# PSUM bank rotation and PE issue order in the last ten attention steps

A Trainium2 kernel in raw Bass, reviewed for correctness before it was run.

## The reference

~~~python
import numpy as np
import jax
import jax.numpy as jnp
def _softmax(x, axis=-1):
    return jax.nn.softmax(x, axis=axis)
def _gelu(x):
    return jax.nn.gelu(x, approximate=True)
def _silu(x):
    return jax.nn.silu(x)
def _sigmoid(x):
    return jax.nn.sigmoid(x)
def _layernorm(x, axis=-1, eps=1e-05):
    m = jnp.mean(x, axis=axis, keepdims=True)
    v = jnp.var(x, axis=axis, keepdims=True)
    return (x - m) / jnp.sqrt(v + eps)
def _scatter_add(tgt, idx, src, axis=0):
    return tgt.at[idx].add(src)
def _segment_sum(src, seg, n):
    return jax.ops.segment_sum(src, seg, n)
kernel_name = 'mk_hybrid_d1_jaxref_r8_90fca9'
def setup_inputs(seed: int=0):
    np.random.seed(seed)
    _w = jnp.asarray
    def _L0_attn_a_setup():
        import jax, jax.numpy as jnp
        import numpy as np
        D_MODEL = 128
        OMEGA_DIM = 64
        VQ_CODES = 32
        VQ_DIM = 64
        N_PARAMS = OMEGA_DIM * (OMEGA_DIM - 1) // 2
        TRIU_R, TRIU_C = np.triu_indices(OMEGA_DIM, k=1)
        RMS_EPS = 1e-06
        NORM_EPS = 1e-12
        def _normalize(v):
            n = jnp.linalg.norm(v, axis=-1, keepdims=True)
            return v / jnp.maximum(n, NORM_EPS)
        def _rmsnorm(x, w):
            ms = jnp.mean(x * x, axis=-1, keepdims=True)
            return x * jax.lax.rsqrt(ms + RMS_EPS) * w
        key = jax.random.key(seed)
        ks = jax.random.split(key, 12)
        B, L = (16, 512)
        s = 0.02
        return {'x': jax.random.normal(ks[0], (B, L, D_MODEL), jnp.float32), 'omega_proj_w': jax.random.normal(ks[1], (N_PARAMS, D_MODEL), jnp.float32) * s, 'omega_proj_b': jnp.zeros((N_PARAMS,), jnp.float32), 'omega_out_w': jax.random.normal(ks[2], (D_MODEL, OMEGA_DIM), jnp.float32) * s, 'omega_out_b': jnp.zeros((D_MODEL,), jnp.float32), 'vq_proj_in_w': jax.random.normal(ks[3], (VQ_DIM, D_MODEL), jnp.float32) * s, 'vq_proj_in_b': jnp.zeros((VQ_DIM,), jnp.float32), 'vq_proj_out_w': jax.random.normal(ks[4], (D_MODEL, VQ_DIM), jnp.float32) * s, 'vq_proj_out_b': jnp.zeros((D_MODEL,), jnp.float32), 'codebook': jax.random.normal(ks[5], (VQ_CODES, VQ_DIM), jnp.float32), 'omega_mix': jnp.float32(0.1), 'vq_mix': jnp.float32(0.05), 'norm_w': jnp.ones((D_MODEL,), jnp.float32)}
    _L0_attn_a_in = _L0_attn_a_setup()
    def _L0_attn_b_setup():
        import jax, jax.numpy as jnp
        import numpy as np
        E = 128
        H = 16
        D = E // H
        def _mha(x, Wq, bq, Wk, bk, Wv, bv, Wo, bo):
            q = jnp.einsum('bse,hde->bhsd', x, Wq) + bq[None, :, None, :]
            k = jnp.einsum('bse,hde->bhsd', x, Wk) + bk[None, :, None, :]
            v = jnp.einsum('bse,hde->bhsd', x, Wv) + bv[None, :, None, :]
            scores = jnp.einsum('bhsd,bhtd->bhst', q, k) / jnp.sqrt(jnp.asarray(D, x.dtype))
            w = jax.nn.softmax(scores, axis=-1)
            o = jnp.einsum('bhst,bhtd->bhsd', w, v)
            B, _, S, _ = o.shape
            o = jnp.transpose(o, (0, 2, 1, 3)).reshape(B, S, H * D)
            return o @ Wo.T + bo
        key = jax.random.key(seed)
        ks = jax.random.split(key, 9)
        s = 0.02
        return {'hidden_state': jax.random.normal(ks[0], (4, 128, E), jnp.float32), 'Wq': jax.random.normal(ks[1], (H, D, E), jnp.float32) * s, 'bq': jax.random.normal(ks[2], (H, D), jnp.float32) * s, 'Wk': jax.random.normal(ks[3], (H, D, E), jnp.float32) * s, 'bk': jax.random.normal(ks[4], (H, D), jnp.float32) * s, 'Wv': jax.random.normal(ks[5], (H, D, E), jnp.float32) * s, 'bv': jax.random.normal(ks[6], (H, D), jnp.float32) * s, 'Wo': jax.random.normal(ks[7], (E, E), jnp.float32) * s, 'bo': jax.random.normal(ks[8], (E,), jnp.float32) * s}
    _L0_attn_b_in = _L0_attn_b_setup()
    def _L0_ffn_setup():
        import jax, jax.numpy as jnp
        import numpy as np
        B, T, D, E, H, K = (4, 256, 128, 8, 256, 2)
        key = jax.random.key(seed)
        k0, k1, k2, k3 = jax.random.split(key, 4)
        x = jax.random.normal(k0, (B, T, D), dtype=jnp.float32)
        router_w = jax.random.normal(k1, (E, D), dtype=jnp.float32) * D ** (-0.5)
        w1 = jax.random.normal(k2, (E, D, H), dtype=jnp.float32) * D ** (-0.5)
        w2 = jax.random.normal(k3, (E, H, D), dtype=jnp.float32) * H ** (-0.5)
        return {'x': x, 'router_w': router_w, 'w1': w1, 'w2': w2}
    _L0_ffn_in = _L0_ffn_setup()
    _d = {'L0_attn_a_x': _L0_attn_a_in['x'], 'L0_attn_a_omega_proj_w': _L0_attn_a_in['omega_proj_w'], 'L0_attn_a_omega_proj_b': _L0_attn_a_in['omega_proj_b'], 'L0_attn_a_omega_out_w': _L0_attn_a_in['omega_out_w'], 'L0_attn_a_omega_out_b': _L0_attn_a_in['omega_out_b'], 'L0_attn_a_vq_proj_in_w': _L0_attn_a_in['vq_proj_in_w'], 'L0_attn_a_vq_proj_in_b': _L0_attn_a_in['vq_proj_in_b'], 'L0_attn_a_vq_proj_out_w': _L0_attn_a_in['vq_proj_out_w'], 'L0_attn_a_vq_proj_out_b': _L0_attn_a_in['vq_proj_out_b'], 'L0_attn_a_codebook': _L0_attn_a_in['codebook'], 'L0_attn_a_omega_mix': _L0_attn_a_in['omega_mix'], 'L0_attn_a_vq_mix': _L0_attn_a_in['vq_mix'], 'L0_attn_a_norm_w': _L0_attn_a_in['norm_w'], 'L0_attn_b_Wq': _L0_attn_b_in['Wq'], 'L0_attn_b_bq': _L0_attn_b_in['bq'], 'L0_attn_b_Wk': _L0_attn_b_in['Wk'], 'L0_attn_b_bk': _L0_attn_b_in['bk'], 'L0_attn_b_Wv': _L0_attn_b_in['Wv'], 'L0_attn_b_bv': _L0_attn_b_in['bv'], 'L0_attn_b_Wo': _L0_attn_b_in['Wo'], 'L0_attn_b_bo': _L0_attn_b_in['bo'], 'L0_ffn_router_w': _L0_ffn_in['router_w'], 'L0_ffn_w1': _L0_ffn_in['w1'], 'L0_ffn_w2': _L0_ffn_in['w2']}
    _x0 = _d['L0_attn_a_x']
    _d['L0_attn_a_x'] = jax.random.normal(jax.random.fold_in(jax.random.key(seed), 1), (4, 1024, 128), dtype=_x0.dtype)
    del _x0
    return _d
def reference(L0_attn_a_x, L0_attn_a_omega_proj_w, L0_attn_a_omega_proj_b, L0_attn_a_omega_out_w, L0_attn_a_omega_out_b, L0_attn_a_vq_proj_in_w, L0_attn_a_vq_proj_in_b, L0_attn_a_vq_proj_out_w, L0_attn_a_vq_proj_out_b, L0_attn_a_codebook, L0_attn_a_omega_mix, L0_attn_a_vq_mix, L0_attn_a_norm_w, L0_attn_b_Wq, L0_attn_b_bq, L0_attn_b_Wk, L0_attn_b_bk, L0_attn_b_Wv, L0_attn_b_bv, L0_attn_b_Wo, L0_attn_b_bo, L0_ffn_router_w, L0_ffn_w1, L0_ffn_w2):
    def _L0_attn_a_ref(x, omega_proj_w, omega_proj_b, omega_out_w, omega_out_b, vq_proj_in_w, vq_proj_in_b, vq_proj_out_w, vq_proj_out_b, codebook, omega_mix, vq_mix, norm_w):
        import jax, jax.numpy as jnp
        import numpy as np
        D_MODEL = 128
        OMEGA_DIM = 64
        VQ_CODES = 32
        VQ_DIM = 64
        N_PARAMS = OMEGA_DIM * (OMEGA_DIM - 1) // 2
        TRIU_R, TRIU_C = np.triu_indices(OMEGA_DIM, k=1)
        RMS_EPS = 1e-06
        NORM_EPS = 1e-12
        def _normalize(v):
            n = jnp.linalg.norm(v, axis=-1, keepdims=True)
            return v / jnp.maximum(n, NORM_EPS)
        def _rmsnorm(x, w):
            ms = jnp.mean(x * x, axis=-1, keepdims=True)
            return x * jax.lax.rsqrt(ms + RMS_EPS) * w
        B = x.shape[0]
        residual = x
        h_mean = jnp.mean(x, axis=1)
        params = h_mean @ omega_proj_w.T + omega_proj_b
        omega = jnp.zeros((B, OMEGA_DIM, OMEGA_DIM), x.dtype).at[:, TRIU_R, TRIU_C].set(params)
        omega = omega - jnp.swapaxes(omega, -1, -2)
        I = jnp.eye(OMEGA_DIM, dtype=x.dtype)
        omega2 = jnp.einsum('bij,bjk->bik', omega, omega)
        omega3 = jnp.einsum('bij,bjk->bik', omega2, omega)
        G = I + omega + 0.5 * omega2 + 1.0 / 6.0 * omega3
        x_head = x[:, :, :OMEGA_DIM]
        x_rotated = jnp.einsum('bld,bde->ble', x_head, G)
        lie_out = x_rotated @ omega_out_w.T + omega_out_b
        vq_input = h_mean @ vq_proj_in_w.T + vq_proj_in_b
        scores = _normalize(vq_input) @ _normalize(codebook).T
        vq_idx = jnp.argmax(scores, axis=-1)
        vq_code = codebook[vq_idx]
        vq_out = vq_input + jax.lax.stop_gradient(vq_code - vq_input)
        vq_contribution = (vq_out @ vq_proj_out_w.T + vq_proj_out_b)[:, None, :]
        out = residual + omega_mix * lie_out + vq_mix * vq_contribution
        return _rmsnorm(out, norm_w)
    def _L0_attn_b_ref(hidden_state, Wq, bq, Wk, bk, Wv, bv, Wo, bo):
        import jax, jax.numpy as jnp
        import numpy as np
        E = 128
        H = 16
        D = E // H
        def _mha(x, Wq, bq, Wk, bk, Wv, bv, Wo, bo):
            q = jnp.einsum('bse,hde->bhsd', x, Wq) + bq[None, :, None, :]
            k = jnp.einsum('bse,hde->bhsd', x, Wk) + bk[None, :, None, :]
            v = jnp.einsum('bse,hde->bhsd', x, Wv) + bv[None, :, None, :]
            scores = jnp.einsum('bhsd,bhtd->bhst', q, k) / jnp.sqrt(jnp.asarray(D, x.dtype))
            w = jax.nn.softmax(scores, axis=-1)
            o = jnp.einsum('bhst,bhtd->bhsd', w, v)
            B, _, S, _ = o.shape
            o = jnp.transpose(o, (0, 2, 1, 3)).reshape(B, S, H * D)
            return o @ Wo.T + bo
        return _mha(hidden_state, Wq, bq, Wk, bk, Wv, bv, Wo, bo)
    def _L0_ffn_ref(x, router_w, w1, w2):
        import jax, jax.numpy as jnp
        import numpy as np
        B, T, D, E, H, K = (4, 256, 128, 8, 256, 2)
        Bb, Tt, Dd = x.shape
        N = Bb * Tt
        logits = jnp.einsum('btd,ed->bte', x, router_w)
        top_vals, top_idx = jax.lax.top_k(logits, K)
        top_w = jax.nn.softmax(top_vals, axis=-1)
        xf = x.reshape(N, Dd)
        h = jnp.einsum('nd,edh->enh', xf, w1)
        h = jnp.square(jax.nn.relu(h))
        y = jnp.einsum('enh,ehd->end', h, w2)
        idx_f = top_idx.reshape(N, K)
        w_f = top_w.reshape(N, K)
        y_sel = y[idx_f, jnp.arange(N)[:, None]]
        out = jnp.einsum('nk,nkd->nd', w_f, y_sel)
        return out.reshape(Bb, Tt, Dd)
    x = L0_attn_a_x
    x = x + _L0_attn_a_ref(_layernorm(x, axis=-1), L0_attn_a_omega_proj_w, L0_attn_a_omega_proj_b, L0_attn_a_omega_out_w, L0_attn_a_omega_out_b, L0_attn_a_vq_proj_in_w, L0_attn_a_vq_proj_in_b, L0_attn_a_vq_proj_out_w, L0_attn_a_vq_proj_out_b, L0_attn_a_codebook, L0_attn_a_omega_mix, L0_attn_a_vq_mix, L0_attn_a_norm_w)
    x = x + _L0_ffn_ref(_layernorm(x, axis=-1), L0_ffn_router_w, L0_ffn_w1, L0_ffn_w2)
    x = x + _L0_attn_b_ref(_layernorm(x, axis=-1), L0_attn_b_Wq, L0_attn_b_bq, L0_attn_b_Wk, L0_attn_b_bk, L0_attn_b_Wv, L0_attn_b_bv, L0_attn_b_Wo, L0_attn_b_bo)
    x = x + _L0_ffn_ref(_layernorm(x, axis=-1), L0_ffn_router_w, L0_ffn_w1, L0_ffn_w2)
    return x
_drawn_inputs = setup_inputs
def setup_inputs(seed=0):
    import zlib
    import numpy as np
    out = dict(_drawn_inputs(seed))
    spreads = {'L0_attn_a_omega_proj_b': (0.0, 0.1),
     'L0_attn_a_omega_out_b': (0.0, 0.287),
     'L0_attn_a_vq_proj_in_b': (0.0, 0.1),
     'L0_attn_a_vq_proj_out_b': (0.0, 0.341),
     'L0_attn_a_norm_w': (1.0, 0.2)}
    factors = {'L0_attn_a_omega_proj_w': 6.003,
     'L0_attn_a_vq_proj_in_w': 8.0,
     'L0_attn_b_Wq': 8.0,
     'L0_attn_b_bq': 8.0,
     'L0_attn_b_Wk': 8.0,
     'L0_attn_b_bk': 8.0,
     'L0_attn_b_Wv': 5.589,
     'L0_attn_b_bv': 5.163,
     'L0_attn_b_Wo': 4.748}
    for name, (base, spread) in spreads.items():
        noise = np.random.default_rng([zlib.crc32(name.encode()), seed]).standard_normal(out[name].shape)
        drawn = base * np.exp(spread * noise) if base else spread * noise
        out[name] = jnp.asarray(drawn.astype(out[name].dtype))
    for name, factor in factors.items():
        out[name] = (out[name] * factor).astype(out[name].dtype)
    return out
~~~

## The kernel before

This version passed the check below.

Parts that the change does not touch are left out, as marked.

~~~python
from contextlib import ExitStack
import concourse.bass as bass
from concourse import mybir
ALU = mybir.AluOpType
ACT = mybir.ActivationFunctionType
AX = mybir.AxisListType
F32 = mybir.dt.float32
F32R = mybir.dt.float32r
I32 = mybir.dt.int32
U32 = mybir.dt.uint32
SP, PE = mybir.EngineType.SP, mybir.EngineType.PE
P = 128
B, L, D = 4, 1024, 128
TPB = L // P
BLK = 512
NBLK = B * L // BLK
TPK = BLK // P
LNA = 4
RMS_GROUPS = ((0, 2), (2, 2), (4, 2), (6, 2))
OD = 64
VD, VC = 64, 32
E, HID = 8, 256
CH = HID // P
H, DH = 16, 8
HG = 4
NG = H // HG
RB = 32
STEPS = 2 * TPB
BSTEPS = NG * STEPS
LN_EPS, RMS_EPS, NORM_EPS = 1e-5, 1e-6, 1e-12
RSQRT_MAGIC = 1597463007.0
OMEGA_HALF = OD * OD // 2
C_ID, C_NMQ, C_NMK, C_IOTA, C_ONE, C_END = 0, 128, 129, 130, 162, 163
def ds(start, n):
    return bass.ds(start, n)
class Chain:
    def __init__(self, eng, sem):
        self.eng, self.sem, self.n = eng, sem, 0
    def __call__(self, ins):
        self.n += 1
        ins.then_inc(self.sem, 1)
        self.eng.wait_ge(self.sem, self.n)
LN_BLOCKS = (NBLK, 0, NBLK)
SEND = 2 * TPB
RT = (2 * L + E * (P - 1)) // P
TG = 4
RGROUPS = -(-RT // TG)
PAIRS = -(-RT // 2)
GROUPS = B * NG
AHEAD = 13
STEP0, STEP1 = -AHEAD, GROUPS * STEPS
ACT_BANKS = 3
def act_task(s):
    if s < 0:
        k = s - STEP0
        return ("v", k) if k < 2 else ("proj", 1, k - 2) if k < 6 else ("turn", 0, 0) if k == 10 else None
    G, kk = divmod(s, STEPS)
    b, g = divmod(G, NG)
    if kk == 5:
        return "turn", G, 1
    if kk == 13 and G + 1 < GROUPS:
        return "turn", G + 1, 0
    if kk % 4 == 0 and G + 2 < GROUPS:
        return "proj", G + 2, kk // 4
    if g == 0 and b > 0 and kk in (6, 9):
        return "rows", b - 1, kk // 8
    if g == 2 and b == 1 and kk in (7, 10):
        return "route", b - 1, kk // 10
    if g == 3 and b < B - 1 and kk in (6, 10):
        return "v", 2 * b + 2 + kk // 8
    if g < 2 and b < B - 1 and kk == 10:
        return "ln", 2, 2 * b + 2 + g
    return None
def max_task(s):
    G, kk = divmod(s, STEPS)
    if G < 0:
        return None
    b, g = divmod(G, NG)
    if kk == 12:
        return "out", 2 * G
# ... lines 81 to 89 left out
def bank_order():
    AR, DR = {}, {}
    for s in range(STEP0, STEP1):
        for j in range(HG):
            if j == HG - 1 and act_task(s):
                AR[act_task(s)] = len(AR)
            if s >= 0:
                AR["exp", s, j] = len(AR)
        for i in range(2):
            if i == 1 and max_task(s):
                DR[max_task(s)] = len(DR)
            if s < STEP1 - AHEAD:
                DR["max", s, i] = len(DR)
    return AR, DR
def hybrid_layer(nc, a, out):
    AR, DR = bank_order()
    ctx = ExitStack()
    with ctx:
        def sb(name, shape, dt=F32):
            return ctx.enter_context(nc.sbuf_tensor(name, shape, dt))
        def ps(name, shape, dt=F32):
            return ctx.enter_context(nc.psum_tensor(name, shape, dt))
        def sem(name):
            return ctx.enter_context(nc.semaphore(name))
# ... lines 114 to 118 left out
        K = sb("K", [P, NG, L], F32R)
        Q = sb("Q", [P, NG, L], F32R)
        PB = sb("PB", [P, 3, HG, BLK])
        SC = sb("SC", [P, 4096])
        VH = sb("VH", [P, 2048])
        Vg = sb("Vg", [P, 2, TPB, HG, RB])
        tr = sb("tr", [P, 2, BLK], F32R)
        turned = sb("turned", [P, BLK])
# ... lines 127 to 147 left out
        one = cst[:, C_ONE:C_END].rearrange("p (a b c) -> p a b c", a=1, b=1)
        hTa = PB[:].rearrange("p a j n -> p (a j n)")
        w_om = SC[:]
        ob = SC[:, 0:1024].rearrange("p (t c) -> p t c", c=P)
        oT2 = SC[:, 1024:2048]
        MX = SC[:, 2048:2560].rearrange("p (t c) -> p t c", c=P)
# ... lines 154 to 161 left out
        hf = VH[:, 1024:2048].rearrange("p (u n) -> p u n", u=2)
        pbf = PB[:].rearrange("p a j n -> p (a j n)")
        hTs = VH[:, 0:1024].rearrange("p (u n) -> p u n", u=2)
        ys = pbf[:, 2048:3584].rearrange("p (u n) -> p u n", u=3)
# ... lines 166 to 176 left out
        xs = [nc.dram_tensor(f"xs{b}", (RT * P, D), F32, kind="Internal").ap() for b in range(B)]
        yd = [nc.dram_tensor(f"yd{b}", (RT * P, D), F32, kind="Internal").ap() for b in range(B)]
        wqf = Vg[:].rearrange("p a t j r -> p (a t j r)")[:, 0:2 * NG * P]
        st = sb("st", [P, LNA * TPK, 6])
        mv = sb("mv", [P, LNA * TPK, 2])
# ... lines 182 to 218 left out
        tw = sb("tw", [1, B, 24], I32)
        mxp = sb("mxp", [P, 2, TPB, HG])
        mxc = sb("mxc", [P, TPK, HG])
        mxr = sb("mxr", [P, TPK, HG])
        rc = sb("rc", [P, TPK, HG])
        vgf = Vg[:].rearrange("p a t j r -> p (a t j r)")
        Ub = vgf[0:OD, 1024:1280].rearrange("p (b j) -> p b j", b=B)
        Nn = SC[0:OD, 1024:1280].rearrange("p (b j) -> p b j", b=B)
# ... lines 227 to 247 left out
        rsn = sb("rsn", [VC, 2])
        ntn = sb("ntn", [VC, 2])
        sc4 = sb("sc4", [B, VC])
        m84 = sb("m84", [B, 8])
        ix4 = sb("ix4", [B, 8], U32)
        if4 = sb("if4", [B, 1])
        oh = sb("oh", [B, VC])
        ohT = sb("ohT", [VC, B])
        pad = sb("pad", [1, 1])
        bvc = sb("bvc", [P, 1])
        mix = small[:, 0:1]
        vqm = small[:, 1:2]
        six = ps("six", [P, 6, BLK])
        big, s1 = six[:, 0:4], six[:, 4:6]
        sm = six[:, 2:6].rearrange("p (r a) n -> p r (a n)", a=2)
        acc = ps("acc", [P, BLK])
        misc = ps("misc", [P, BLK])
        act_banks = (six[:, 0, :], six[:, 1, :], misc[:])
        S = {n: sem(n) for n in (
            "x0_loaded", "x1_loaded", "x2_loaded", "x3_loaded", "cst_loaded", "w1_loaded", "w2_loaded",
            "wom_loaded", "vq_loaded", "attw_loaded", "wqk_loaded", "ub_loaded",
            "dve_step", "h_ready", "shift_ready", "h_scaled", "bias_loaded", "bias_turned",  "lnt_done", "ht_ready", "hlo_ready",
            "wqk_split", "pool_zeroed", "fills_done",
            "hm_ready", "vqp_done", "par_done", "par_taken", "ubt_done", "nn_ready", "om_done", "om_taken",
            "cn_ready", "cnt_done", "cnt_taken", "vsc_done", "oh_ready", "oht_done", "oht_taken", "code_done",
            "vq_ready", "crow_done", "crow_ready", "mg_ready", "cb_ready", "cbr_done", "cbr_taken", "cbb_done",
            "cbb_ready", "a2_done", "a2_sq", "t_ready", "x1_ready",
            "empty_ready", "emptied0", "emptied1", "emptied2", "emptied3", "tri_ready", "tri_step", "rows_ready", "rows_turned", "rows_stored",
            "lgs_done", "d2_ready", "ed2_ready", "both_ready", "rank_done", "dest_ready", "tw_ready",
            "sent0", "sent1", "sent2", "sent3", "line0", "line1", "line2", "line3", "line4", "line5",
            "lines_turned", "lines_stored", "hidp_done", "rlp_done", "unitp_turned", "sqp_done", "yp_done", "yg_stored",
            "scale_ready", "rows_early", "both_early", "tiles_ready", "early_step", "places_early",
            "weights_ready", "stats_known", "mix_step", "pool_mixed", "kept0", "kept1", "kept2", "back00", "back01", "back10", "back11", "back20", "back21", "back30", "back31", "mixed",
            "act_filled", "act_taken", "max_filled", "max_taken", "pv_done", "acc_stored",
            "qkp_done", "qkp_taken", "qk_split", "high_masked", "mx_ready", "pool_step", "mx_merged", "q_shifted", "qs_ready",
            "ot_done", "o_normed", "obt_done", "obt_stored", "wo_done", "x_added", "x_biased",
            "vg_ready", "out_stored", "mx_zeroed")}
        G_ = S.__getitem__
# ... lines 286 to 300 left out
            return G_("rows_ready"), 2 * (beside_index(f, b)) + u + 1
        def places_known(f, b):
            if f and b == 0:
                return G_("places_early"), 1
            return G_("tw_ready"), beside_index(f, b) + 1
        def ln_beside(kind, n):
            return sum(("ln", k, m) not in AR for k in range(kind + 1) for m in range(LN_BLOCKS[k])
                       if (k, m) <= (kind, n))
        def h_turned(kind, n):
            if ("ln", kind, n) in AR:
                return G_("act_filled"), AR["ln", kind, n] + 1
            return G_("lnt_done"), ln_beside(kind, n)
        def h_copied(kind, n):
            if ("ln", kind, n) in AR:
                return G_("act_taken"), AR["ln", kind, n] + 1
            return G_("ht_ready"), ln_beside(kind, n)
        def mx_taken(G, half):
            return G_("mx_ready"), 2 * G + half + 1
        def act_taken(*key):
            return G_("act_taken"), AR[key] + 1
        def max_taken(*key):
            return G_("max_taken"), DR[key] + 1
        def bank_a1(n):
            return misc[:] if n % 2 == 0 else acc[:]
        def bank_a2(n):
            return six[:, n, :] if n < 6 else acc[:] if n == 6 else six[:, 3, :]
        line_bank, unit_bank = s1[:, 0, :], big[:, 2, :]
        def result_bank(n):
            return big[:, 3, :] if n % 2 else acc[:]
        def rows_bank(f, b):
            return six[:, 3, :] if f and b < 3 else misc[:]
        def route_bank(f, b):
            return six[:, 0, :] if f == 0 and b == 0 else s1[:, 1, :]
        def pair_count(n):
            return PAIRS * (n // RGROUPS) + min(PAIRS, 2 * (n % RGROUPS) + 2)
        def wait_kept(engine, f, b):
            for k in range(3):
# ... lines 338 to 348 left out
        def _(sp):
# ... lines 350 to 386 left out
            def load_lines(f, b):
# ... lines 388 to 391 left out
                for g in range(RGROUPS):
                    if n:
                        sp.wait_ge(G_(f"line{g}"), 16 * n)
                    if f and b == 0 and g == 0:
                        sp.wait_ge(G_("act_filled"), AR["exp", STEP1 - STEPS - 1, HG - 1] + 1)
                    if f and b == 0 and g == 4:
                        sp.wait_ge(G_("act_filled"), len(AR))
                    t = slice(TG * g, min(RT, TG * (g + 1)))
                    sp.dma_start(lines_in[b][:, t, :], xs[b].rearrange("(r p) d -> p r d", p=P)[:, t, :]
# ... lines 401 to 412 left out
            for f in range(2):
                load_lines(f, 0)
                for m in range(RGROUPS * B):
                    if m % RGROUPS == RGROUPS - 3 and m // RGROUPS + 1 < B:
                        load_lines(f, m // RGROUPS + 1)
                    if m:
                        keep_lines(f, *divmod(m - 1, RGROUPS))
                keep_lines(f, B - 1, RGROUPS - 1)
            for b in range(B):
# ... lines 422 to 426 left out
        def _(pl):
# ... lines 428 to 497 left out
            pl.wait_ge(G_("wqk_split"), 4)
            pl.memset(Vg[:], 0.0).then_inc(G_("pool_zeroed"), 1)
            pl.wait_ge(G_("pool_zeroed"), 1)
            pl.memset(Vg[:, :, :, :, DH:DH + 1], 1.0).then_inc(G_("pool_zeroed"), 1)
            send(0, 2)
            fetch_batch(0, 0)
# ... lines 504 to 520 left out
            def group_values(g):
                v = Vst.rearrange("p (t h d) -> p t h d", t=TPB, d=DH)[:, :, HG * g:HG * (g + 1), :]
                pl.tensor_tensor(Vg[:, g % 2, :, :, 0:DH], v, one.broadcast_to([P, TPB, HG, DH]), ALU.mult).then_inc(G_("vg_ready"), 1)
            def split_out(G, task):
                if G == 0:
                    pl.wait_ge(G_("qkp_taken"), task + 1)
                else:
                    pl.wait_ge(*act_taken("proj", G, task))
                dst = (Q if task % 2 else K)[:, G % NG, (task // 2) * BLK:(task // 2 + 1) * BLK]
                mask = nmq if task % 2 else nmk
# ... lines 531 to 558 left out
            def shift_queries(G, half):
                pl.wait_ge(*act_taken("turn", G, half))
                qh = Q[:, G % NG, half * BLK:(half + 1) * BLK]
                pl.tensor_tensor(qh, turned[:], qh.bitcast(F32), ALU.add).then_inc(G_("q_shifted"), 1)
# ... lines 563 to 605 left out
            pl.memset(MX, 0.0).then_inc(G_("mx_zeroed"), 1)
            pl.wait_ge(*act_taken("v", 1))
            pl.wait_ge(G_("pool_zeroed"), 2)
            group_values(0)
# ... lines 610 to 616 left out
            for G in range(GROUPS):
# ... lines 618 to 620 left out
                if g < NG - 1:
                    if G:
                        pl.wait_ge(G_("pv_done"), STEPS * G)
                    group_values(g + 1)
                minus_max(G, 1)
# ... lines 626 to 646 left out
                if g == NG - 1 and b < B - 1:
                    pl.wait_ge(*act_taken("v", 2 * b + 3))
                    pl.wait_ge(G_("pv_done"), STEPS * G)
                    group_values(0)
                if G + 2 < GROUPS:
# ... lines 652 to 673 left out
        def _(act):
            def ht_out(kind, n, guard=None):
# ... lines 676 to 681 left out
                act.activation(hTh[:, ds((n % 4) * BLK, BLK)], bank, ACT.Copy
                               ).then_inc(G_("act_taken" if ring else "ht_ready"), 1)
            def first_norm(n):
                act.wait_ge(G_("shift_ready"), n // LNA + 1)
# ... lines 686 to 716 left out
            def proj_out(G, task):
# ... lines 718 to 727 left out
                act.activation(qf[:, q, :], bank, ACT.Identity, bias=bias, scale=DH ** -0.5 if q else 1.0
                               ).then_inc(G_("act_taken" if G else "qkp_taken"), 1)
            def lo_free(kind, n):
                return G_("hlo_ready"), low_count(kind, n) - 2
# ... lines 732 to 760 left out
            def experts(f):
                lines_out(f, 0, 0)
                for s in range(PAIRS * B):
                    b, q = divmod(s, PAIRS)
                    if q % 2 == 0 and s + 2 < PAIRS * B:
                        lines_out(f, *divmod(s // 2 + 1, RGROUPS))
                    square_pair(f, b, q)
                    if s % 2 and s >= 3:
                        result_out(f, *divmod((s - 3) // 2, RGROUPS))
                    for route, k in routed_beside(f, s):
                        if k in (5, 6):
# ... lines 772 to 781 left out
            def experts_begin():
# ... lines 783 to 792 left out
                for u in range(2):
                    rows_out(0, 1, u)
                second_weight(0, 1)
                act.wait_ge(G_("attw_loaded"), 64)
                act.activation(bqs, bqk[:, 0:NG], ACT.Copy, scale=DH ** -0.5).then_inc(G_("qs_ready"), 1)
                act.wait_ge(G_("qs_ready"), 1)
                act.wait_ge(G_("ub_loaded"), 32 * B)
            def routed_late(kk):
                if kk in (7, 8, 10, 11):
                    rows_out(1, kk // 9 + 1, (7, 8, 10, 11).index(kk) % 2)
                elif kk == 13:
                    second_weight(1, 1)
            def attention_end(e):
                if e in (2, 3):
                    act.wait_ge(G_("obt_done"), e - 1)
                    act.activation(oT2[:, (e - 2) * BLK:(e - 1) * BLK], misc[:], ACT.Copy).then_inc(G_("obt_stored"), 1)
            def taken_bank(*key):
                act.wait_ge(G_("act_filled"), AR[key] + 1)
                return act_banks[AR[key] % ACT_BANKS]
            experts_begin()
            experts(0)
            def side_task(s):
                task = act_task(s)
                if task is None:
                    return
                if task[0] == "v":
                    if task[1] >= 2 and task[1] % 2 == 0:
                        act.wait_ge(G_("vg_ready"), 2 * task[1])
                    act.activation(Vst[:, (task[1] % 2) * BLK:(task[1] % 2 + 1) * BLK], taken_bank(*task), ACT.Copy
                                   ).then_inc(G_("act_taken"), 1)
                elif task[0] == "proj":
                    proj_out(*task[1:])
                elif task[0] == "route":
                    act.activation(hfe[:, task[2] * BLK:(task[2] + 1) * BLK], taken_bank(*task), ACT.Copy
                                   ).then_inc(G_("act_taken"), 1)
                elif task[0] == "turn":
                    if 2 * task[1] + task[2]:
                        act.wait_ge(G_("q_shifted"), 2 * task[1] + task[2])
                    act.activation(turned[:], taken_bank(*task), ACT.Copy).then_inc(G_("act_taken"), 1)
                elif task[0] == "rows":
                    act.activation(oT2[:, task[2] * BLK:(task[2] + 1) * BLK], taken_bank(*task), ACT.Copy
                                   ).then_inc(G_("act_taken"), 1)
                else:
                    ht_out(2, task[2], lo_free(2, task[2]))
            def acc_out(i):
                act.wait_ge(G_("pv_done"), 8 * (i + 1))
                if i:
                    act.wait_ge(G_("max_filled"), DR["out", i - 1] + 1)
                act.activation(accS, acc[:], ACT.Copy).then_inc(G_("acc_stored"), 1)
            for s in range(STEP0, STEP1):
                if s < 0:
                    side_task(s)
                if s == 0:
                    wait_kept(act, 0, 3)
                for j in range(HG if s >= 0 else 0):
                    if j == HG - 1:
                        side_task(s)
                    scores = taken_bank("exp", s, j)
                    if j == 0 and s >= 3:
                        act.wait_ge(G_("pv_done"), s - 2)
                    act.activation(PB[:, s % 3, j, :], scores, ACT.Exp).then_inc(G_("act_taken"), 1)
                    if j == 2 and s % 8 == 1 and s > 1:
                        acc_out(s // 8 - 1)
                if s == (2 * NG - 1) * STEPS + 2:
                    second_weight(1, 0)
                if s // STEPS == GROUPS - 1:
                    routed_late(s % STEPS)
            acc_out(8 * B - 1)
            experts(1)
        @block.vector
        def _(dve):
            link = Chain(dve, G_("dve_step"))
            def rsqrt_guess(v, y):
                yi = y.bitcast(I32)
                link(dve.tensor_scalar(yi, v.bitcast(I32), 1, None, ALU.arith_shift_right))
                link(dve.tensor_scalar(yi, yi, -1.0, RSQRT_MAGIC, ALU.mult, ALU.add))
            def rsqrt_cubic(v, y, t):
                link(dve.tensor_tensor(t, y, y, ALU.mult))
                link(dve.tensor_tensor(t, t, v, ALU.mult))
                link(dve.scalar_tensor_tensor(out=t, in0=t, scalar=-10.0 / 3.0, in1=t, op0=ALU.add, op1=ALU.mult))
# ... lines 873 to 1204 left out
            def norm_pieces(b, i):
# ... lines 1206 to 1208 left out
                for piece in (2 * i, 2 * i + 1):
                    scale_piece(b, piece, mv2[:, tiles], rs2[:, tiles])
            def routed_late(kk):
                if kk == 3:
                    dve.wait_ge(G_("rows_early"), 2)
# ... lines 1214 to 1222 left out
            def attention_end(e):
# ... lines 1224 to 1226 left out
                elif e in (3, 4):
                    dve.wait_ge(G_("wo_done"), e - 2)
                    add_output(B - 1, e - 3, misc[:]).then_inc(G_("x_added"), 1)
            def taken_slot(*key):
                dve.wait_ge(G_("max_filled"), DR[key] + 1)
                return sm[:, DR[key] % 2, :]
            def maxima(s, i):
                t, th = divmod((s + AHEAD) % STEPS, 2)
                dst = mxp[:, th, t, 0:HG:HG - 1] if i else mxp[:, th, t, 1:HG - 1]
                dve.reduce_max(dst, taken_slot("max", s, i).rearrange("p (a n) -> p a n", a=2),
                               AX.X).then_inc(G_("max_taken"), 1)
            def merge_maxima(s, half):
                n = 2 * ((s + AHEAD) // STEPS) + half
                dve.wait_ge(*max_taken("max", s, 1))
                if n:
                    dve.wait_ge(G_("mx_ready"), n)
# ... lines 1243 to 1256 left out
            def side_task(s):
# ... lines 1258 to 1261 left out
                if task[0] == "out":
                    normalise(task[1], slot).then_inc(G_("max_taken"), 1)
                elif task[0] == "logits":
                    dve.tensor_copy(lgb[:], slot[:, 0:TPB * E].rearrange("p (t e) -> p t e", e=E)
                                    ).then_inc(G_("max_taken"), 1)
                elif task[0] == "rank":
                    dve.tensor_copy(rankS[:], slot[:, 0:(TPB + 1) * E]).then_inc(G_("max_taken"), 1)
                else:
                    add_output(task[1], task[2], slot).then_inc(G_("max_taken"), 1)
            experts_begin()
            experts(0)
# ... lines 1273 to 1294 left out
            def early_step(b, g, kk):
                if g == 1 and kk in (1, 4, 8, 9, 11, 15):
                    k = (1, 4, 8, 9, 11, 15).index(kk)
                    if k == 0:
                        dve.wait_ge(*max_taken("wo", b, 1))
                    scale_piece(b, k, mv[:, 0:TPB], rs[:, 0:TPB])
                    if k == 5:
                        dve.sem_inc(G_("scale_ready"), 1)
                elif g == 2 and kk == 15:
                    dve.wait_ge(*max_taken("logits", b))
                    largest_two()
                elif g == 3 and kk == 0:
# ... lines 1307 to 1311 left out
                elif g == 3 and kk == 9:
                    dve.wait_ge(*max_taken("rank", b))
                    link(dve.tensor_scalar(tilesi[:], rankS[:, TPB * E:], float(P - 1), None, ALU.add))
                    link(dve.tensor_scalar(tilesi[:], tilesi[:], 7, None, ALU.arith_shift_right))
# ... lines 1316 to 1338 left out
        def _(pe):
# ... lines 1340 to 1359 left out
            pe.matmul(s1[0:VD, 0, 0:B], wpi, hm[:], start=True, stop=True)
            pe.matmul(s1[0:B, 0, 64:128], hm[:], wpi, start=True, stop=True).then_inc(G_("vqp_done"), 1)
            pe.wait_ge(G_("wom_loaded"), 16)
            def omega_params(c):
# ... lines 1364 to 1374 left out
            pe.wait_ge(G_("cnt_taken"), 1)
            pe.matmul(s1[0:B, 1, 64:64 + VC], vnT[:], cnT[:], start=True, stop=True).then_inc(G_("vsc_done"), 1)
            omega_params(6)
            omega_params(7)
            pe.wait_ge(G_("oh_ready"), 1)
            pe.transpose(s1[0:VC, 1, 128:128 + B], oh[:], ident[0:B, 0:B]).then_inc(G_("oht_done"), 1)
            pe.wait_ge(G_("oht_taken"), 1)
            pe.matmul(s1[0:VD, 1, 160:160 + B], code, ohT[:], start=True, stop=True).then_inc(G_("code_done"), 1)
            pe.wait_ge(G_("vq_ready"), 1)
            for b in range(B):
# ... lines 1385 to 1409 left out
            def second_rows(n):
# ... lines 1411 to 1414 left out
                for i in range(TPK):
                    T = n * TPK + i
# ... lines 1417 to 1496 left out
            def lines_result(f, b, q):
# ... lines 1498 to 1502 left out
                if f and group == RGROUPS * B:
                    pe.wait_ge(G_("acc_stored"), 8 * B)
                for r in range(2 * q, min(RT, 2 * q + 2)):
                    for c in range(CH):
# ... lines 1507 to 1511 left out
            def experts(f):
# ... lines 1513 to 1515 left out
                for s in range(PAIRS * B):
# ... lines 1517 to 1519 left out
                    elif q % 2 and s + 3 < PAIRS * B:
                        find_experts(f, *divmod((s + 3) // 2, RGROUPS))
                    lines_hidden(f, b, q)
                    if s:
                        units_turned(f, *divmod(s - 1, PAIRS))
                    if s >= 2:
                        lines_result(f, *divmod(s - 2, PAIRS))
                    for route, k in routed_beside(f, s):
                        if k in (5, 6):
# ... lines 1529 to 1552 left out
            def experts_begin():
# ... lines 1554 to 1556 left out
                pe.wait_ge(G_("vq_loaded"), 13 * 16)
                pe.matmul(misc[0:1, 256:256 + D], bvc[:], woT[:], start=True, stop=False)
                pe.matmul(misc[0:1, 256:256 + D], ones[0:1, 0:1], row[0:1, 2, :], start=False, stop=True
                          ).then_inc(G_("cbr_done"), 1)
                pe.wait_ge(G_("cbr_taken"), 1)
                pe.matmul(misc[:, 0:D], ones[0:1, :], cbrow, start=True, stop=True).then_inc(G_("cbb_done"), 1)
                pe.wait_ge(G_("cbb_ready"), 1)
                for u in range(2):
# ... lines 1565 to 1574 left out
                pe.wait_ge(G_("w2_loaded"), 16)
            def routed_late(kk):
                if kk == 6:
                    pe.wait_ge(*max_taken("max", STEP1 - AHEAD - 1, 1))
                if kk in (6, 7, 9, 10):
                    turn_rows(1, kk // 9 + 1, (6, 7, 9, 10).index(kk) % 2)
# ... lines 1581 to 1586 left out
            def attention_end(e):
                if e == 0:
                    pe.wait_ge(G_("acc_stored"), 8 * B)
                    turn_output(misc[:]).then_inc(G_("ot_done"), 1)
                elif e == 1:
# ... lines 1592 to 1608 left out
            def values(r, bank):
                for i in range(TPK):
                    ins = pe.matmul(bank[:, i * P:(i + 1) * P], hf[:, r, i * P:(i + 1) * P], wvT[:],
                                    start=True, stop=True)
                return ins
            def turn_maxima(slot):
                for i in range(TPK):
                    ins = pe.transpose(slot[:, i * P:(i + 1) * P], MX[:, i, :], ident)
                return ins
            def turn_output(slot):
                for t in range(TPK):
                    ins = pe.transpose(slot[:, t * P:(t + 1) * P], accS[:, t * P:(t + 1) * P], ident)
                return ins
            def output_transpose(r, bank):
                for t in range(TPK):
                    ins = pe.transpose(bank[:, t * P:(t + 1) * P], ob[:, TPK * r + t, :], ident)
                return ins
            def output_times_wo(r, slot):
                for t in range(TPK):
                    c = (TPK * r + t) * P
                    ins = pe.matmul(slot[:, t * P:(t + 1) * P], oT2[:, c:c + P], woT[:], start=True, stop=True)
                return ins
            def free_bank(*key):
                n = AR[key]
                if n >= ACT_BANKS:
                    pe.wait_ge(G_("act_taken"), n - ACT_BANKS + 1)
                return act_banks[n % ACT_BANKS]
            def free_slot(*key):
                n = DR[key]
                if n >= 2:
                    pe.wait_ge(G_("max_taken"), n - 1)
                return sm[:, n % 2, :]
            def scores(s, j):
                G, kk = divmod(s, STEPS)
                u, t = divmod(kk, TPB)
                bank = free_bank("exp", s, j)
                if j == 0 and t == 0:
                    pe.wait_ge(G_("q_shifted"), 2 * G + u + 1)
                rows = slice(RB * j, RB * (j + 1))
                pe.matmul(bank, K[rows, G % NG, t * P:(t + 1) * P], Q[rows, G % NG, u * BLK:(u + 1) * BLK],
                          start=True, stop=True).then_inc(G_("act_filled"), 1)
            def first_pass(s, i):
                G, kk = divmod(s + AHEAD, STEPS)
                t, th = divmod(kk, 2)
                if kk == 0 and i == 0:
                    pe.wait_ge(G_("qk_split"), 4 * G + 4)
                slot = free_slot("max", s, i)
                for c in range(2):
                    j = (HG - 1) * c if i else 1 + c
                    rows = slice(RB * j, RB * (j + 1))
                    ins = pe.matmul(slot[:, c * BLK:(c + 1) * BLK], Q[rows, G % NG, t * P:(t + 1) * P],
                                    K[rows, G % NG, th * BLK:(th + 1) * BLK], start=True, stop=True)
                ins.then_inc(G_("max_filled"), 1)
            def times_values(s, half):
                G, kk = divmod(s, STEPS)
                t = kk % TPB
                if half == 0:
                    pe.wait_ge(*act_taken("exp", s, HG - 1))
                    if kk == 0:
                        pe.wait_ge(G_("vg_ready"), G + 1)
                    if t == 0 and s:
                        pe.wait_ge(G_("acc_stored"), s // 8)
                n = slice(half * BLK // 2, (half + 1) * BLK // 2)
                for j in range(HG):
                    ins = pe.matmul(acc[RB * j:RB * (j + 1), n], Vg[:, G % 2, t, j, :], PB[:, s % 3, j, n],
                                    start=(t == 0 and half == 0), stop=(t == TPB - 1), skip_group_check=True)
                if half:
                    ins.then_inc(G_("pv_done"), 1)
            def fill_for_act(s):
                task = act_task(s)
                if task is None:
                    return
# ... lines 1681 to 1695 left out
                elif task[0] == "rows":
                    pe.wait_ge(*max_taken("out", 8 * task[1] + 6 + task[2]))
                    output_transpose(task[2], free_bank(*task)).then_inc(G_("act_filled"), 1)
                else:
                    ln_transpose(task[1], task[2], free_bank(*task)).then_inc(G_("act_filled"), 1)
            def fill_for_max(s):
                task = max_task(s) if s < STEP1 else None
                if task is None:
                    return
                if task[0] == "out":
                    pe.wait_ge(G_("acc_stored"), task[1] + 1)
                    turn_output(free_slot(*task)).then_inc(G_("max_filled"), 1)
                elif task[0] == "logits":
                    pe.wait_ge(*act_taken("route", task[1], 1))
                    router(free_slot(*task), hfe).then_inc(G_("max_filled"), 1)
                elif task[0] == "rank":
                    pe.wait_ge(G_("both_early"), task[1] + 1)
                    rank_lines(free_slot(*task)[:, 0:(TPB + 1) * E]).then_inc(G_("max_filled"), 1)
                else:
                    pe.wait_ge(*act_taken("rows", task[1], 1))
                    output_times_wo(task[2], free_slot(*task)).then_inc(G_("max_filled"), 1)
            experts_begin()
            experts(0)
            pe.wait_ge(G_("rlp_done"), PAIRS * B)
            pe.wait_ge(G_("yg_stored"), RGROUPS * B)
            pe.wait_ge(G_("qkp_taken"), 4)
            first_pass(STEP0, 0)
            fill_for_max(STEP0)
            first_pass(STEP0, 1)
            for s in range(STEP0, STEP1):
                fill_for_act(s)
                if s > 1:
                    times_values(s - 2, 1)
                if s >= 0:
                    scores(s, 3)
                if s + 1 < STEP1 - AHEAD:
                    first_pass(s + 1, 0)
                if 0 <= s + 1 < STEP1:
                    scores(s + 1, 0)
                fill_for_max(s + 1)
                if s > 0:
                    times_values(s - 1, 0)
                if 0 <= s + 1 < STEP1:
                    scores(s + 1, 1)
                if s + 1 < STEP1 - AHEAD:
                    first_pass(s + 1, 1)
                if 0 <= s + 1 < STEP1:
                    scores(s + 1, 2)
                if s // STEPS == GROUPS - 1:
                    routed_late(s % STEPS)
            times_values(STEP1 - 2, 1)
            times_values(STEP1 - 1, 0)
            times_values(STEP1 - 1, 1)
            pe.wait_ge(G_("max_taken"), len(DR))
            pe.wait_ge(G_("act_taken"), len(AR))
            experts(1)
def kernel(**inputs):
    import numpy as np
    import concourse.bacc as bacc
    from concourse.bass_utils import run_bass_kernel_spmd
    g = {k: np.asarray(v) for k, v in inputs.items()}
    pa, pb, pf = "L0_attn_a_", "L0_attn_b_", "L0_ffn_"
    r, c = np.triu_indices(OD, k=1)
    wom = np.zeros((D, OD * OD), np.float32)
    wom[:, r * OD + c] = g[pa + "omega_proj_w"].T
    bom = np.zeros((1, OD * OD), np.float32)
    bom[0, r * OD + c] = g[pa + "omega_proj_b"]
    def stacked(w):
        o = np.zeros((D, NG, HG, RB), np.float32)
        t = w.reshape(NG, HG, DH, D).transpose(3, 0, 1, 2)
        for k in range(3):
            o[:, :, :, k * DH:(k + 1) * DH] = t
        return o.reshape(D, NG * P)
    def stacked_bias(v, one):
        o = np.zeros((NG, HG, RB), np.float32)
        for k in range(3):
            o[:, :, k * DH:(k + 1) * DH] = v.reshape(NG, HG, DH)
        o[:, :, 3 * DH:3 * DH + 2] = one
        return o.reshape(NG, P).T
    cst = np.zeros((P, C_END), np.float32)
    cst[:, :P] = np.eye(P)
    rows = np.arange(P) % RB
    cst[:, C_NMQ] = np.where((rows >= 2 * DH) & (rows < 3 * DH), -1.0, 0.0)
    cst[:, C_NMK] = np.where((rows >= DH) & (rows < 2 * DH), -1.0, 0.0)
# ... lines 1780 to 1796 left out
    for name, v in arrays.items():
        v = np.ascontiguousarray(v)
        feeds[f"in_{name}"] = v
        aps[name] = nc.dram_tensor(f"in_{name}", v.shape, mybir.dt.from_np(v.dtype), kind="ExternalInput").ap()
    res = nc.dram_tensor("out_0", (B, L, D), F32, kind="ExternalOutput").ap()
# ... lines 1802 to 1805 left out
~~~

## The change

Once the first-pass maxima and the last side tasks of ACT are over, the maxima slots stand mostly idle. From step `LATE` (246 of 256) the change gives the score ring a fourth PSUM bank, `six[:, 2, :]`, so that PE can run further ahead of the ACT exponentials. It also fuses the two half-width value products of a step into one full-width pass, `times_all_values`, and reorders the PE loop around it. `acc_out` moves one exponential earlier to free `acc` sooner.

~~~diff
--- before.py
+++ after.py
@@ -49,8 +49,10 @@
 GROUPS = B * NG
 AHEAD = 13
 STEP0, STEP1 = -AHEAD, GROUPS * STEPS
 ACT_BANKS = 3
+LATE_BANKS = 4
+LATE = STEP1 - STEPS + 6
 def act_task(s):
     if s < 0:
         k = s - STEP0
         return ("v", k) if k < 2 else ("proj", 1, k - 2) if k < 6 else ("turn", 0, 0) if k == 10 else None
@@ -262,8 +264,10 @@
         sm = six[:, 2:6].rearrange("p (r a) n -> p r (a n)", a=2)
         acc = ps("acc", [P, BLK])
         misc = ps("misc", [P, BLK])
         act_banks = (six[:, 0, :], six[:, 1, :], misc[:])
+        late_first = AR["exp", LATE, 0]
+        late_banks = (six[:, 2, :],) + tuple(act_banks[(late_first + k) % ACT_BANKS] for k in range(ACT_BANKS))
         S = {n: sem(n) for n in (
             "x0_loaded", "x1_loaded", "x2_loaded", "x3_loaded", "cst_loaded", "w1_loaded", "w2_loaded",
             "wom_loaded", "vq_loaded", "attw_loaded", "wqk_loaded", "ub_loaded",
             "dve_step", "h_ready", "shift_ready", "h_scaled", "bias_loaded", "bias_turned",  "lnt_done", "ht_ready", "hlo_ready",
@@ -315,8 +319,12 @@
                 return G_("act_taken"), AR["ln", kind, n] + 1
             return G_("ht_ready"), ln_beside(kind, n)
         def mx_taken(G, half):
             return G_("mx_ready"), 2 * G + half + 1
+        def act_bank(n):
+            if n >= late_first:
+                return late_banks[(n - late_first) % LATE_BANKS]
+            return act_banks[n % ACT_BANKS]
         def act_taken(*key):
             return G_("act_taken"), AR[key] + 1
         def max_taken(*key):
             return G_("max_taken"), DR[key] + 1
@@ -807,9 +815,9 @@
                     act.wait_ge(G_("obt_done"), e - 1)
                     act.activation(oT2[:, (e - 2) * BLK:(e - 1) * BLK], misc[:], ACT.Copy).then_inc(G_("obt_stored"), 1)
             def taken_bank(*key):
                 act.wait_ge(G_("act_filled"), AR[key] + 1)
-                return act_banks[AR[key] % ACT_BANKS]
+                return act_bank(AR[key])
             experts_begin()
             experts(0)
             def side_task(s):
                 task = act_task(s)
@@ -850,9 +858,9 @@
                     scores = taken_bank("exp", s, j)
                     if j == 0 and s >= 3:
                         act.wait_ge(G_("pv_done"), s - 2)
                     act.activation(PB[:, s % 3, j, :], scores, ACT.Exp).then_inc(G_("act_taken"), 1)
-                    if j == 2 and s % 8 == 1 and s > 1:
+                    if j == (1 if s >= LATE else 2) and s % 8 == 1 and s > 1:
                         acc_out(s // 8 - 1)
                 if s == (2 * NG - 1) * STEPS + 2:
                     second_weight(1, 0)
                 if s // STEPS == GROUPS - 1:
@@ -1629,11 +1637,15 @@
                     ins = pe.matmul(slot[:, t * P:(t + 1) * P], oT2[:, c:c + P], woT[:], start=True, stop=True)
                 return ins
             def free_bank(*key):
                 n = AR[key]
-                if n >= ACT_BANKS:
+                if n == late_first:
+                    pe.wait_ge(*max_taken("out", 8 * B - 3))
+                if n > late_first:
+                    pe.wait_ge(G_("act_taken"), n - LATE_BANKS + 1)
+                elif n >= ACT_BANKS:
                     pe.wait_ge(G_("act_taken"), n - ACT_BANKS + 1)
-                return act_banks[n % ACT_BANKS]
+                return act_bank(n)
             def free_slot(*key):
                 n = DR[key]
                 if n >= 2:
                     pe.wait_ge(G_("max_taken"), n - 1)
@@ -1658,8 +1670,18 @@
                     rows = slice(RB * j, RB * (j + 1))
                     ins = pe.matmul(slot[:, c * BLK:(c + 1) * BLK], Q[rows, G % NG, t * P:(t + 1) * P],
                                     K[rows, G % NG, th * BLK:(th + 1) * BLK], start=True, stop=True)
                 ins.then_inc(G_("max_filled"), 1)
+            def times_all_values(s):
+                G, kk = divmod(s, STEPS)
+                t = kk % TPB
+                pe.wait_ge(*act_taken("exp", s, HG - 1))
+                if t == 0:
+                    pe.wait_ge(G_("acc_stored"), s // 8)
+                for j in range(HG):
+                    ins = pe.matmul(acc[RB * j:RB * (j + 1), :], Vg[:, G % 2, t, j, :], PB[:, s % 3, j, :],
+                                    start=(t == 0), stop=(t == TPB - 1), skip_group_check=True)
+                ins.then_inc(G_("pv_done"), 1)
             def times_values(s, half):
                 G, kk = divmod(s, STEPS)
                 t = kk % TPB
                 if half == 0:
@@ -1721,32 +1743,42 @@
             pe.wait_ge(G_("qkp_taken"), 4)
             first_pass(STEP0, 0)
             fill_for_max(STEP0)
             first_pass(STEP0, 1)
-            for s in range(STEP0, STEP1):
+            for s in range(STEP0, LATE):
                 fill_for_act(s)
                 if s > 1:
                     times_values(s - 2, 1)
                 if s >= 0:
                     scores(s, 3)
                 if s + 1 < STEP1 - AHEAD:
                     first_pass(s + 1, 0)
-                if 0 <= s + 1 < STEP1:
+                if 0 <= s + 1:
                     scores(s + 1, 0)
                 fill_for_max(s + 1)
                 if s > 0:
                     times_values(s - 1, 0)
-                if 0 <= s + 1 < STEP1:
+                if 0 <= s + 1:
                     scores(s + 1, 1)
                 if s + 1 < STEP1 - AHEAD:
                     first_pass(s + 1, 1)
-                if 0 <= s + 1 < STEP1:
+                if 0 <= s + 1:
                     scores(s + 1, 2)
                 if s // STEPS == GROUPS - 1:
                     routed_late(s % STEPS)
-            times_values(STEP1 - 2, 1)
-            times_values(STEP1 - 1, 0)
-            times_values(STEP1 - 1, 1)
+            times_values(LATE - 2, 1)
+            scores(LATE, 3)
+            for s in range(LATE, STEP1):
+                if s + 1 < STEP1:
+                    scores(s + 1, 0)
+                    scores(s + 1, 1)
+                fill_for_max(s + 1)
+                times_all_values(s - 1)
+                if s + 1 < STEP1:
+                    scores(s + 1, 2)
+                    scores(s + 1, 3)
+                routed_late(s % STEPS)
+            times_all_values(STEP1 - 1)
             pe.wait_ge(G_("max_taken"), len(DR))
             pe.wait_ge(G_("act_taken"), len(AR))
             experts(1)
 def kernel(**inputs):
~~~

## The check

The check is the build for the chip, then a run in the instruction-level simulator with its race detector on. The run must end, and the outputs must be finite and agree with the reference within bounds. The ways it can end:

A. it passes
B. a data race: two accesses to the same memory (SBUF, PSUM or DRAM) that nothing orders, a PSUM bank conflict among them
C. a semaphore race: a wait that different increments can meet, or an increment or clear that is not ordered with a wait and can change what the wait sees
D. deadlock or hang: instructions wait on each other for ever, whether the build finds the cycle, the simulator stops, or the run times out
E. NaN or inf turns up in an output or on the way
F. wrong values: finite, but they differ from the reference by more than the check allows
G. a read of memory that was never written or still holds another tile's data, or an access out of bounds
H. the build refuses the kernel: no space, an operand or instruction that the hardware rules do not allow, or a check of the builder such as low-precision accumulation
I. the chip stops the program with an error

## The review, before the run

Constants: STEPS = 16, GROUPS = 16, STEP1 = 256, AHEAD = 13, LATE = 246 (group 15, kk = 6).

**Ring counts over the switch: safe.** From s = 246 `act_task` returns None, since the last task is the turn at kk = 5. Score j of each late step therefore uses `late_banks[j]`.
- Entry late_first+1 takes the bank of late_first-3. It waits for `n - LATE_BANKS + 1` = late_first-2, which is exactly enough.
- Entries +2 and +3 follow the same pattern, and +4 waits for late_first+1.
- PE and ACT both use `act_bank(n)`.

**Value products: safe.**
- The old loop ends with 244 half 0. `times_values(LATE - 2, 1)` completes 244, and the new loop covers 245 to 254. The tail does 255, so `pv_done` reaches 256.
- Exp s waits for `pv_done` ≥ s-2, which protects `PB[:, s % 3]`.
- At s = 248 each j starts its own 32-row quadrant, so the start flags do not clear one another.
- No vg wait is needed, because kk = 0 of group 15 lies before LATE.

**acc and deadlock: safe.** `times_all_values(248)` runs in trip 249 and waits for `acc_stored` ≥ 31. `acc_out(30)` follows exp(249,1), whose scores were issued in trip 248, and it needs `pv_done` ≥ 248, which trip 248 delivers. The wait on out 29 in `free_bank` runs in trip 245. Out 29 must be filled before that; its place, probably kk = 4, is in omitted lines.

**Bank six 2: least trust.** `sm` views banks 2..5 as two slots, slot 0 = banks 2 and 3, slot 1 = banks 4 and 5. `free_slot` still returns `sm[:, n % 2, :]`. One max task falls after LATE: `if kk == 12: return "out", 2 * G` gives out 30 at s = 252. Its slot follows from its place in DR:
- maxima: 256 steps × 2 = 512;
- outs 0 to 29: 30;
- wo: two halves for batches 0 to 2, since batch 3 is done in `attention_end`: 6;
- logits: one, because only batch 0 has route keys;
- rank: one, for the same early batch.

That makes 550 entries before it, so DR["out", 30] = 550, which is even: slot 0. `turn_output` writes the first 512 columns of the slot, which is exactly `six[:, 2, :]`. Out 29 has index 549 and sits in slot 1, so the new wait on `max_taken("out", 8 * B - 3)` clears earlier users but says nothing about this later one. Some `max_task` lines are omitted, but the branches of `fill_for_max` fix the kinds, and the keys they wait on fix the counts.

In trip s = 251 PE does the following:
1. `scores(252, 0)` writes bank 2 once exp(251,0) is taken.
2. `scores(252, 1)` follows once exp(251,1) is taken.
3. `fill_for_max(252)` waits only for `acc_stored` ≥ 31 and `max_taken` ≥ 549, and then four transposes overwrite bank 2.

ACT reads bank 2 for exp(252,0) after `act_filled` for that score. Nothing orders that read with the transposes. ACT still has exp(251,2) and exp(251,3) to do, so the scores would probably be overwritten before they are read.

A second unordered pair follows. DVE reads out 30 from bank 2 in `normalise`, while `scores(253, 0)` in trip 252 waits only for exp(252,0) on `act_taken`, never for out 30 on `max_taken`. The Trainium skill's PSUM page says that accesses of two engines to one bank and quadrant must be kept apart by semaphores.

Without a detector the result would be wrong weights for head 0 of the last group and probably a damaged out 30. The race detector should report first.

**Other banks.** Late row turns use six 3, and `route_bank` for the second expert pass is six 5. Neither meets bank 2. Six 4 would have been free after out 29.

**Operands and numerics.** A 512-column fp32 output fills one bank. Fusing the halves does not alter any column's sum.

Chances: A 14%, B 74%, C 1%, D 4%, E 1%, F 4%, G 1%, H 1%, I 0%.
Forecast: B.

## The result

The version failed with a data race.

~~~text
PsumBankConflict: PSUM bank conflict (core 0): Activation READ(six) and the earlier PE WRITE(six) both use PSUM bank 2, partitions 0-31, and nothing orders them: the earlier instruction is PE instruction #5348 and engine Activation is only synchronized with PE instructions through #5343. Two engines may not access one 2048-byte PSUM bank within the same 32-partition quadrant at the same time, reads included and whether or not their bytes overlap (here partitions 0-127 on PE and 0-127 on Activation): the bank is one single-ported RAM per partition and the hardware does not arbitrate. On trn2 the NEFF runs to completion and NRT reports TRAINIUM_NC_ERROR_TYPE_PSUM_COLLISION (NRT_EXEC_COMPLETED_WITH_ERR, code 1004), a colliding read can return corrupted data and a colliding Activation or DVE write is mostly dropped; measured for every pairing of a PE write, an Activation read or write and a DVE read or write in one block, clean across quadrants and across banks. Order the two with a semaphore wait, or put them on different banks. (neuron-cc's scheduler fences such pairs, in a pass concourse does not run; Tile serializes the accesses to each PSUM bank.)
Prior Instruction I-17698 :  PE Matmult out=[dt.float32@six_set+1408:[[3072, 128], [1, 128]]] in=[dt.float32@cst_set:[[163, 128], [1, 128]], dt.float32@SC_set+2944:[[4096, 128], [1, 128]]] start_tensor_calc=True stop_tensor_calc=True is_transpose=True tile_size=(128, 128) tile_position=(0, 0)  update:S[max_filled]++1
Current Instruction I-5045 : ACT Activation wait:S[pv_done]>=250 out=[dt.float32@PB_set:[[6144, 128], [1, 512]]] in=[dt.float32@six_set+1024:[[3072, 128], [1, 512]], 0, 1, 0] func=ActivationFunctionType.Exp  update:S[act_taken]++1
~~~

## The repair

A later version passed the same check. Against the failing version:

~~~diff
--- before.py
+++ after.py
@@ -260,19 +260,19 @@
         mix = small[:, 0:1]
         vqm = small[:, 1:2]
         six = ps("six", [P, 6, BLK])
         big, s1 = six[:, 0:4], six[:, 4:6]
         sm = six[:, 2:6].rearrange("p (r a) n -> p r (a n)", a=2)
         acc = ps("acc", [P, BLK])
         misc = ps("misc", [P, BLK])
         act_banks = (six[:, 0, :], six[:, 1, :], misc[:])
         late_first = AR["exp", LATE, 0]
-        late_banks = (six[:, 2, :],) + tuple(act_banks[(late_first + k) % ACT_BANKS] for k in range(ACT_BANKS))
+        late_banks = (s1[:, 0, :],) + tuple(act_banks[(late_first + k) % ACT_BANKS] for k in range(ACT_BANKS))
         S = {n: sem(n) for n in (
             "x0_loaded", "x1_loaded", "x2_loaded", "x3_loaded", "cst_loaded", "w1_loaded", "w2_loaded",
             "wom_loaded", "vq_loaded", "attw_loaded", "wqk_loaded", "ub_loaded",
             "dve_step", "h_ready", "shift_ready", "h_scaled", "bias_loaded", "bias_turned",  "lnt_done", "ht_ready", "hlo_ready",
             "wqk_split", "pool_zeroed", "fills_done",
             "hm_ready", "vqp_done", "par_done", "par_taken", "ubt_done", "nn_ready", "om_done", "om_taken",
             "cn_ready", "cnt_done", "cnt_taken", "vsc_done", "oh_ready", "oht_done", "oht_taken", "code_done",
             "vq_ready", "crow_done", "crow_ready", "mg_ready", "cb_ready", "cbr_done", "cbr_taken", "cbb_done",
             "cbb_ready", "a2_done", "a2_sq", "t_ready", "x1_ready",
~~~

## Why

**The fault.** The change puts `six[:, 2, :]` into the ACT ring as `late_banks[0]`. The same bank is still the first half of a maxima slot: `sm = six[:, 2:6].rearrange("p (r a) n -> p r (a n)", a=2)` makes slot 0 out of banks 2 and 3, and `free_slot` goes on handing it out by `sm[:, n % 2, :]`. Each ring has its own counter. `free_bank` looks at `act_taken`, and `free_slot` looks at `max_taken`. Bank 2 now belongs to both rings.

The join that the change adds is `pe.wait_ge(*max_taken("out", 8 * B - 3))`, executed once for `late_first`. It closes off the users up to out 29. One max task is left after it: `if kk == 12: return "out", 2 * G`, which in group 15 is out 30 at step 252.

**The tool's message, counted out.**
- The ACT instruction has `wait:S[pv_done]>=250`. The code emits that wait as `s - 2` for j = 0, so it is exp(252, 0).
- It reads `six_set+1024`. With 512 columns to a bank, that is bank 2.
- The PE instruction is a transpose to `six_set+1408`, which is 1024 + 3 × 128, and it increments `max_filled`. It is the fourth transpose of `turn_output`, in slot 0. This fits an even index for out 30.

**Order on PE.** Trip 251 of the second loop issues `scores(252, 0)`, `scores(252, 1)` and then `fill_for_max(252)`. The fill waits for `acc_stored` ≥ 31 and for the maxima ring. Neither depends on exp(252, 0).

On ACT, exp(252, 0) waits for `act_filled` of its own score, which comes before the transposes. The message says ACT is synchronized through PE #5343 and the transpose is #5348. That fits #5343 being `scores(252, 0)`, followed by one score and four transposes, if waits are not counted as instructions. The message gives the transpose as the earlier access; in that order the score in bank 2 is overwritten before exp reads it.

**A second pair.** `scores(253, 0)` takes bank 2 again after exp(252, 0), with no wait in the printed lines for DVE's read of out 30. The run stopped before anything could be said about that pair (not run).

**The repair.** The one changed line makes the extra bank `s1[:, 0, :]`. Since `s1 = six[:, 4:6]`, this is bank 4, the first half of slot 1. By the count of DR, out 29 (index 549) is the last user of slot 1 and out 30 (index 550) goes to slot 0. The existing wait on out 29 therefore covers every earlier user of bank 4, and no later max task touches it.

After the loop, `line_bank = s1[:, 0, :]` takes bank 4 again. By then PE has waited for `len(DR)` and `len(AR)`. The unordered pairs on bank 2 vanish, so this cures the sharing and does not merely quiet the checker.

The ring arithmetic, `times_all_values`, the loop split and the earlier `acc_out` are the same in the repaired version, which passed. They had no part in the fault.

**Not settled.** Most of `max_task` is omitted, so the figures 549 and 550 rest on reading the kinds of task out of `fill_for_max`. Giving 549 to out 29 also takes its omitted step to lie after the last maximum, as kk = 4 would. Of these figures the tool bears out only the parity of 550: out 30 lies in slot 0. No run shows what values the failing version would have produced.

## On a chip

It would do harm: nothing orders the transposes with exp(252, 0), so by the code exp can read transposed output in place of scores. If the accesses meet in time, the Trainium skill's PSUM page says the hardware does not arbitrate, a colliding read returns wrong data and the run ends with status 1004. No run on a chip is shown.

## The review in hindsight

The review named the fault, the step and the letter. The deciding work was carrying the maxima ring past LATE instead of stopping at the new wait. It found the one remaining task at kk = 12, counted 550 entries before it, and concluded "which is even: slot 0". The tool's address `six_set+1408` bears out that slot.

It then listed the PE order of trip 251 and saw that the fill does not depend on exp(252,0), which is the pair the tool reported. Its remark that "Six 4 would have been free after out 29" is the bank the repair takes. Its count of the wo, logits and rank entries leans on omitted lines, and the review says so.

## What to carry to other kernels

When a ring borrows a PSUM bank from another ring, list every use the lender still makes after the hand-over, down to its last entry, and work out the slot of each by index. A single wait at the hand-over orders only the earlier users. If one later use remains, look for a bank of the lender that this use does not fall on, and check that the wait covers the last earlier user of that bank. Check as well every use of that bank outside both rings, during the borrowing and after it.
